# A change to a kernel

A Trainium2 kernel in raw Bass. Each change is traced through the code before it is run; then its result is given, and at the end why.

## The inputs

From the reference program:

~~~python
kernel_name = 'mk_prb_d1_jaxref_r2_76ea37'
_drawn_inputs = setup_inputs
def setup_inputs(seed: int=0):
    np.random.seed(seed)
    _w = jnp.asarray
    def _L0_attn_setup():
        import jax, jax.numpy as jnp
        import numpy as np
        HEADS = 8
        KS = 4
        ST = 2
        key = jax.random.key(seed)
        k1, k2, k3, k4 = jax.random.split(key, 4)
        B, L, C = (8, 1024, 512)
        s = C ** (-0.5)
        x = jax.random.normal(k1, (B, L, C), dtype=jnp.float32)
        w_qkv = jax.random.normal(k2, (C, 3 * C), dtype=jnp.float32) * s
        w_out = jax.random.normal(k3, (C, C), dtype=jnp.float32) * s
        b_out = jax.random.normal(k4, (C,), dtype=jnp.float32)
        return {'x': x, 'w_qkv': w_qkv, 'w_out': w_out, 'b_out': b_out}
    _L0_attn_in = _L0_attn_setup()
    def _L0_ffn_setup():
        import jax, jax.numpy as jnp
        import numpy as np
        BLOCK = 16
        _GRID = jnp.array([0.0, 0.5, 1.0, 1.5, 2.0, 3.0, 4.0, 6.0], dtype=jnp.float32)
        _MID = jnp.array([0.25, 0.75, 1.25, 1.75, 2.5, 3.5, 5.0], dtype=jnp.float32)
        def fp4_quant_dequant(x):
            shape = x.shape
            xb = x.reshape(shape[:-1] + (shape[-1] // BLOCK, BLOCK))
            scale = jnp.max(jnp.abs(xb), axis=-1, keepdims=True) / 6.0
            scale = jnp.maximum(scale, jnp.float32(1e-12))
            xn = xb / scale
            idx = jnp.searchsorted(_MID, jnp.abs(xn))
            q = _GRID[idx] * jnp.sign(xn) * scale
            return q.reshape(shape)
        def fp4_linear(x, w):
            xq = fp4_quant_dequant(x)
            wq = fp4_quant_dequant(w)
            return jnp.einsum('bsk,nk->bsn', xq, wq)
        key = jax.random.key(seed)
        k1, k2, k3, k4 = jax.random.split(key, 4)
        H, I = (512, 1408)
        x = jax.random.normal(k1, (4, 2048, H), dtype=jnp.float32)
        w_gate = jax.random.normal(k2, (I, H), dtype=jnp.float32) * 0.02
        w_up = jax.random.normal(k3, (I, H), dtype=jnp.float32) * 0.02
        w_down = jax.random.normal(k4, (H, I), dtype=jnp.float32) * 0.02
        return {'x': x, 'w_gate': w_gate, 'w_up': w_up, 'w_down': w_down}
    _L0_ffn_in = _L0_ffn_setup()
    _d = {'L0_attn_x': _L0_attn_in['x'], 'L0_attn_w_qkv': _L0_attn_in['w_qkv'], 'L0_attn_w_out': _L0_attn_in['w_out'], 'L0_attn_b_out': _L0_attn_in['b_out'], 'L0_ffn_w_gate': _L0_ffn_in['w_gate'], 'L0_ffn_w_up': _L0_ffn_in['w_up'], 'L0_ffn_w_down': _L0_ffn_in['w_down']}
    _x0 = _d['L0_attn_x']
    _d['L0_attn_x'] = jax.random.normal(jax.random.fold_in(jax.random.key(seed), 1), (8, 1024, 512), dtype=_x0.dtype)
    del _x0
    return _d
def setup_inputs(seed=0):
    import zlib
    import numpy as np
    out = dict(_drawn_inputs(seed))
    spreads = {}
    factors = {}
    for name, (base, spread) in spreads.items():
        noise = np.random.default_rng([zlib.crc32(name.encode()), seed]).standard_normal(out[name].shape)
        drawn = base * np.exp(spread * noise) if base else spread * noise
        out[name] = jnp.asarray(drawn.astype(out[name].dtype))
    for name, factor in factors.items():
        out[name] = (out[name] * factor).astype(out[name].dtype)
    return out
~~~

## The kernel

This version passes the check below. Parts that the changes do not touch are left out, as marked.

~~~python
from contextlib import ExitStack
import numpy as np
import concourse.bass as bass
from concourse import mybir
ALU = mybir.AluOpType
ACT = mybir.ActivationFunctionType
F32 = mybir.dt.float32
F16 = mybir.dt.float16
I32 = mybir.dt.int32
AX = mybir.AxisListType
P = 128
B, L, C = 8, 1024, 512
HEADS = 8
DH = C // HEADS
FF = 1408
KC = C // P
FC = FF // P
TPB = L // P
NT = B * TPB
QB = 16
XB = C // QB
HB = FF // QB
BLK = 32
WIN = 4
NWIN = L // BLK + 1
# ... lines 26 to 30 left out
W_TOP = 2.0 ** 13
QKV_GAIN = 2.0 ** -19
# ... lines 33 to 40 left out
def constants():
    t = np.arange(P) % BLK
    s = np.arange(BLK)
    pt, ps = t[:, None] // 2, s[None, :] // 2
    first = np.where((ps == pt - 1) | (ps == pt), 0.0, NEG)
    second = np.where((ps == pt) | (ps == pt + 1), 0.0, NEG)
# ... lines 47 to 53 left out
    count = np.full((P, 3), 2.0)
    count[:2, 0] = 1.0
    count[P - 2:, 2] = 1.0
    small = np.concatenate([masks.reshape(P, -1), valid.reshape(P, -1), count], 1).astype(np.float32)
    return small, np.eye(P, dtype=np.float16)
LOOP = B - 2
# ... lines 60 to 66 left out
def follow(steps, do, b, looped=False):
    for step in steps.split():
        c = b + step.count("+") - step.count("'")
        if (looped or "*" not in step) and (not isinstance(c, int) or 0 <= c < B):
            do[step[0]](c, int(step[1:].strip("+'*")))
def batches(engine, first, second, do):
# ... lines 73 to 78 left out
    follow(second, do, B - 2)
    follow(first, do, B - 1)
    follow(second, do, B - 1)
    follow(first, do, B)
def since(engine, sem, count):
    if not isinstance(count, int) or count > 0:
        engine.wait_ge(sem, count)
def attention(nc, x, w_qkv, w_out, b_out, w_gate, w_up, w_down, small, ident, part, normed, ready, late, idn, wsc):
    NQKV = 3 * C
    with ExitStack() as ctx:
        def sb(name, shape, dt=F32):
            return ctx.enter_context(nc.sbuf_tensor(name, shape, dt))
        def sem(name):
            return ctx.enter_context(nc.semaphore(name))
        space = late[:, :, :, :, :].rearrange("p u a n j -> p (u a n j)")
        sizes = [2 * KC * NQKV, 2 * KC * L, 2 * TPB * C, 2 * 4 * C]
        ends = [sum(sizes[:n]) for n in range(5)]
        wq = space[:, ends[0]:ends[1]].rearrange("p (a k n) -> p a k n", a=2, k=KC)
        xt = space[:, ends[1]:ends[2]].rearrange("p (a k n) -> p a k n", a=2, k=KC)
        xb = space[:, ends[2]:ends[3]].bitcast(F32).rearrange("p (t c) -> p t c", t=TPB)
        xn = space[:, ends[3]:ends[4]].bitcast(F32).rearrange("p (t c) -> p t c", t=4)
# ... lines 100 to 106 stand in the diff
        mv = sb("mv", [P, TPB, 2])
        st = sb("st", [P, TPB, 6])
        ln = sb("ln", [P, TPB, 3])
        xh = sb("xh", [P, 4, 2, C], F16)
        qk = sb("qk", [P, 2 * KC, L])
        v = sb("v", [P, TPB, C])
        qke = sb("qke", [P, 2 * KC, NWIN, WIN])
        ve = sb("ve", [P, C])
        sm = sb("sm", [P, 3, 2, HEADS, BLK])
        mx = sb("mx", [P, 3, 2, HEADS])
        rs = sb("rs", [P, 3, 2, HEADS])
        rv = sb("rv", [P, 3, 2, HEADS])
        pw = sb("pw", [P, HEADS, BLK])
        pt = sb("pt", [P, HEADS, P])
        ot = sb("ot", [P, KC, L])
        oe = sb("oe", [P, KC, NWIN, WIN])
        oh = sb("oh", [P, 4, 2, KC, P], F16)
        res = sb("res", [P, 4, C])
        raw = sb("raw", [P, 3, C])
        wm = sb("wm", [P, C])
        wh = sb("wh", [P, 2, C], F16)
        wt = sb("wt", [P, 2, 4, P], F16)
# ... lines 129 to 146 stand in the diff
        tr_done, tr_out = sem("tr_done"), sem("tr_out")
        qkv_done, qkv_out, packed = sem("qkv_done"), sem("qkv_out"), sem("packed")
        ve_in = sem("ve_in")
        s_done, masked, maxed, shifted, exped = sem("s_done"), sem("masked"), sem("maxed"), sem("shifted"), sem("exped")
        summed, inverse, weighed = sem("summed"), sem("inverse"), sem("weighed")
        scaled, p_done, p_turned = sem("scaled"), sem("p_done"), sem("p_turned")
        pv_done, o_out, o_edge, o_full, o_hi, o_lo = (sem("pv_done"), sem("o_out"), sem("o_edge"), sem("o_full"),
                                                      sem("o_hi"), sem("o_lo"))
        proj_done, biased, final = sem("proj_done"), sem("biased"), sem("final")
        pt_zero = sem("pt_zero")
        held = [sem(f"held_{e}") for e in ("dve", "pe", "pool", "sp")]
# ... lines 158 to 166 left out
        f = {n: sem(f"f_{n}") for n in ("maxima", "scales", "nudged", "inverse", "gained", "scaled", "rounder", "lifted",
# ... lines 168 to 183 left out
        def chunk(n):
            v = ot[:, :, :].rearrange("p c t -> p (c t)")
            return v[:, n % 2 * 4 * C:(n % 2 + 1) * 4 * C].rearrange("p (n k) -> p n k", n=4)
        def q_use(n):
            return 12 * (n // 8) + n % 8
        def v_use(i):
            return 12 * (i // 4) + 8 + i % 4
        @block.sync
        def _(sp):
            for q, n in per_batch.items():
                sp.sem_inc(q, n)
            for q in (*stored, *kept, *r_in, *f_in):
# ... lines 196 to 203 stand in the diff
                sp.dma_start(xb[:, i, :], x_t[b * TPB + i]).then_inc(x_in[i], 16)
            def keep(b, i):
                sp.wait_ge(xn_done, at(b, TPB, i))
                hold(sp, held[3])
                sp.dma_start(normed_t[b * TPB + i], xn[:, i % 4, :]).then_inc(kept[i % 4], 16)
            def edge_values(b, i):
                sp.wait_ge(qkv_out, at(b, QKV, v_use(i)))
                sp.wait_ge(pv_done, at(b, ATT, turn[EDGE] - ATT))
                hold(sp, held[3])
                for r in (0, 1, BLK - 2, BLK - 1):
                    n = 4
# ... lines 215 to 217 left out
                    sp.dma_start(ve[to:to + WIN * (n - 1) + 1:WIN, :],
                                 v[r:r + BLK * (n - 1) + 1:BLK, i, :]).then_inc(ve_in, 16)
            def residual(b, i):
                sp.wait_ge(stored[i % 4], 16 * at(b, 2, i // 4 - 1))
                hold(sp, held[3])
                sp.dma_start(res[:, i % 4, :], x_t[b * TPB + i]).then_inc(r_in[i % 4], 16)
            def store(b, i):
                sp.wait_ge(final, at(b, TPB, i))
                hold(sp, held[3])
                sp.dma_start(part_t[b * TPB + i], res[:, i % 4, :]).then_inc(stored[i % 4], 16)
            def load_unit(b, j):
# ... lines 229 to 233 left out
            def keep_unit(b, j):
# ... lines 235 to 237 left out
            def load_maxima(b, n):
                if isinstance(b, int) and b == 0:
# ... lines 240 to 245 left out
                        to = chunk(n)[:, 0:size, :]
                    else:
                        src = c[:, 4 * g * P:(4 * g + size) * P].rearrange("(r p) k -> p r k", p=P)
                        to = chunk(n)[:, :, 0:size * P]
                    sp.dma_start(to, src).then_inc(m_in[n % 2], 16)
            def load_ready(b, n):
                if isinstance(b, int) and b == B - 1:
                    if n == 0:
                        sp.wait_ge(qkv_done, at(b, QKV, QKV - 1))
                        for q in kept:
                            sp.wait_ge(q, 16 * at(b, 2, 1))
# ... lines 257 to 291 stand in the diff
                hold(pool, held[2])
                pool.tensor_scalar(ln[:, r, 0], mv[:, r, 1], EPS, None, ALU.add).then_inc(ln_step, 1)
                pool.wait_ge(ln_step, at(b, 4, 2 * g))
                pool.tensor_tensor(ln[:, r, 1], ln[:, r, 0], sc[:, 8:12], ALU.pow).then_inc(ln_step, 1)
                pool.wait_ge(ln_step, at(b, 4, 2 * g + 1))
                hold(pool, held[2])
                pool.tensor_scalar(ln[:, r, 2], ln[:, r, 1], XN_GAIN, None, ALU.mult).then_inc(ln_done, 1)
            def low(b, i):
                pool.wait_ge(xhi_done, at(b, TPB, i))
                pool.tensor_tensor(xh[:, i % 4, 1, :], xn[:, i % 4, :], xh[:, i % 4, 0, :],
                                   ALU.subtract).then_inc(xlo_done, 1)
            def add_bias(b, i):
                pool.wait_ge(r_in[i % 4], 16 * at(b, 2, i // 4))
                pool.tensor_tensor(res[:, i % 4, :], res[:, i % 4, :],
                                   bias[:, 1 if 0 < i < TPB - 1 else (0 if i == 0 else 2), :],
                                   ALU.add).then_inc(biased, 1)
            def shift(b, a):
                pool.wait_ge(maxed, at(b, ATT, a))
                pool.tensor_tensor(sm[:, a % 3], sm[:, a % 3], mx[:, a % 3].unsqueeze(3).to_broadcast([P, 2, HEADS, BLK]),
                                   ALU.subtract).then_inc(shifted, 1)
            def weigh(b, a):
                pool.wait_ge(weighed, at(b, ATT, a))
                pool.tensor_tensor(sm[:, a % 3], sm[:, a % 3], rv[:, a % 3].unsqueeze(3).to_broadcast([P, 2, HEADS, BLK]),
                                   ALU.mult).then_inc(scaled, 1)
# ... lines 316 to 318 left out
            def out_low(b, i):
                pool.wait_ge(o_hi, at(b, TPB, i))
                pool.tensor_tensor(oh[:, i % 4, 1], ot[:, :, i * P:(i + 1) * P], oh[:, i % 4, 0],
                                   ALU.subtract).then_inc(o_lo, 1)
            def scale_unit(b, j):
                v = raw[:, j % 3, :].rearrange("p (n q) -> p n q", q=QB)
                pool.wait_ge(f["inverse"], at(b, PER, j))
                pool.tensor_tensor(v, v, bs[:, j % 2, 2].unsqueeze(2).to_broadcast([P, XB, QB]),
                                   ALU.mult).then_inc(f["scaled"], 1)
            def value_unit(b, j):
                v = raw[:, j % 3, :].rearrange("p (n q) -> p n q", q=QB)
                pool.wait_ge(f["rounded"], at(b, PER, j))
                pool.wait_ge(f["gained"], at(b, PER, j))
                pool.tensor_tensor(v, v, bs[:, j % 2, 3].unsqueeze(2).to_broadcast([P, XB, QB]),
                                   ALU.mult).then_inc(f["valued"], 1)
            def all_tops(b, n):
                if isinstance(b, int) and b == 0:
                    for n in range(2):
                        pool.wait_ge(m_top, n + 1)
# ... lines 338 to 350 stand in the diff
            def link(ins):
# ... lines 352 to 388 stand in the diff
                dve.bn_stats(st[:, i, :], xb[:, i, :]).then_inc(stats, 1)
                dve.wait_ge(stats, at(b, TPB, i))
                hold(dve, held[0])
                dve.bn_aggr(mv[:, i, :], st[:, i, :]).then_inc(mv_done, 1)
            def mask_scores(b, a):
                kind = 1 if order[a] == EDGE else 0
                dve.wait_ge(s_done, at(b, ATT, a))
                dve.wait_ge(p_done, at(b, ATT, a - 3))
                half = HEADS // 2 * BLK
                dve.tensor_tensor(sm[:, a % 3].rearrange("p w (e h) s -> p w e (h s)", e=2),
                                  sps[:, :, 0:half].unsqueeze(1).to_broadcast([P, 2, 2, half]),
# ... lines 400 to 402 left out
                dve.tensor_reduce(mx[:, a % 3], sm[:, a % 3], AX.X, ALU.max).then_inc(maxed, 1)
            def sums(b, a):
                kind = 1 if order[a] == EDGE else 0
                dve.wait_ge(exped, at(b, ATT, a))
                dve.tensor_reduce(rs[:, a % 3], sm[:, a % 3], AX.X, ALU.add).then_inc(summed, 1)
# ... lines 408 to 410 left out
                dve.tensor_tensor(rv[:, a % 3], rs[:, a % 3], valid[:, kind], ALU.mult).then_inc(weighed, 1)
            def turn_weights(b, a):
                dve.wait_ge(p_done, at(b, ATT, a))
                dve.wait_ge(pv_done, at(b, ATT, a - 1))
                for j in range(P // BLK):
                    r = slice(j * BLK, (j + 1) * BLK)
                    last = dve.transpose(pt[r, :, r], pw[r])
                last.then_inc(p_turned, 1)
            def pack_edges(b, g):
# ... lines 420 to 423 left out
                dve.tensor_copy(qke[:, :, j, 2:4], src[:, :, :, 0:2]).then_inc(packed, 1)
                j = slice(16 * g + 1, 16 * g + 17)
                dve.tensor_copy(qke[:, :, j, 0:2], src[:, :, :, BLK - 2:BLK]).then_inc(packed, 1)
            def add_edges(b, i):
                o = ot[:, :, i * P:(i + 1) * P].rearrange("p c (j t) -> p c j t", t=BLK)
                dve.wait_ge(o_out, at(b, ATT, max(turn[i], turn[EDGE])))
                dve.tensor_tensor(o[:, :, :, 0:2], o[:, :, :, 0:2], oe[:, :, 4 * i:4 * i + 4, 2:4],
                                  ALU.add).then_inc(o_edge, 1)
                dve.tensor_tensor(o[:, :, :, BLK - 2:BLK], o[:, :, :, BLK - 2:BLK],
                                  oe[:, :, 4 * i + 1:4 * i + 5, 0:2], ALU.add).then_inc(o_full, 1)
            def finish(b, i):
                dve.wait_ge(proj_done, at(b, TPB, i))
                dve.wait_ge(biased, at(b, TPB, i))
                dve.scalar_tensor_tensor(res[:, i % 4, :], prj[:, :], sc[:, 5:6], res[:, i % 4, :],
                                         ALU.mult, ALU.add).then_inc(final, 1)
            def normalize(b, i):
# ... lines 440 to 442 left out
                dve.tensor_scalar(xn[:, i % 4, :], xb[:, i, :], mv[:, i, 0:1], ln[:, i, 2:3],
                                  ALU.subtract, ALU.mult).then_inc(xn_done, 1)
            def unit_scales(b, j):
# ... lines 446 to 448 left out
                dve.tensor_reduce(m[:, 0], raw[:, j % 3, :].rearrange("p (n q) -> p n q", q=QB), AX.X, ALU.max,
                                  apply_absolute_value=True).then_inc(f["maxima"], 1)
                dve.wait_ge(f["maxima"], at(b, PER, j))
                dve.tensor_scalar(m[:, 1], m[:, 0], 1.0 / 6.0, 1e-12, ALU.mult, ALU.max).then_inc(f["scales"], 1)
                dve.wait_ge(f["scales"], at(b, PER, j))
                dve.tensor_scalar(m[:, 2], m[:, 1], NUDGE, None, ALU.mult).then_inc(f["nudged"], 1)
                dve.tensor_scalar(m[:, 3], m[:, 1], wsc[:, 6:7] if j % 3 < 2 else wsc[:, 7:8], -SCALE_TOP,
                                  ALU.mult, ALU.mult).then_inc(f["gained"], 1)
                dve.wait_ge(f["nudged"], at(b, PER, j))
                dve.reciprocal(m[:, 2], m[:, 2]).then_inc(f["inverse"], 1)
            def round_unit(b, j):
# ... lines 460 to 463 left out
                dve.scalar_tensor_tensor(v, wm[:, :], ROUND_MIN, v, ALU.max, ALU.subtract).then_inc(f["rounded"], 1)
            def low_unit(b, j):
                dve.wait_ge(f["high"], at(b, PER, j))
                dve.tensor_tensor(wh[:, 1], raw[:, j % 3, :], wh[:, 0], ALU.subtract).then_inc(f["low"], 1)
            def maxima(b, n):
                if isinstance(b, int) and b == 0:
# ... lines 470 to 472 left out
                    dve.tensor_reduce(tops[:, n:n + 1], v, AX.XY, ALU.max, apply_absolute_value=True)\
                        .then_inc(m_done, 1)
            def unit_gains(b, n):
                if isinstance(b, int) and b == 0:
                    dve.wait_ge(m_done, 9)
                    dve.tensor_reduce(wsc[:, 0:1], tops[:, 0:6], AX.X, ALU.max).then_inc(m_top, 1)
                    dve.tensor_reduce(wsc[:, 1:2], tops[:, 6:9], AX.X, ALU.max).then_inc(m_top, 1)
                    dve.wait_ge(m_all, 2)
                    dve.tensor_scalar(wsc[:, 0:2], wsc[:, 2:4], 1.0 / 6.0, 1e-12, ALU.mult, ALU.max).then_inc(m_step, 1)
                    dve.wait_ge(m_step, 1)
                    dve.tensor_scalar(wsc[:, 2:4].bitcast(I32), wsc[:, 0:2].bitcast(I32), 0x7F800000, None,
                                      ALU.bitwise_and).then_inc(m_step, 1)
                    dve.wait_ge(m_step, 2)
                    dve.reciprocal(wsc[:, 6:8], wsc[:, 2:4]).then_inc(m_step, 1)
                    dve.tensor_scalar(wsc[:, 4:5], wsc[:, 2:3], SCALE_TOP ** -2 / XN_GAIN, None,
# ... lines 488 to 512 stand in the diff
                act.activation(xh[:, i % 4, 0, :], xn[:, i % 4, :], ACT.Copy).then_inc(xhi_done, 1)
            def turned(b, i):
                act.wait_ge(tr_done, at(b, TPB, i))
                act.wait_ge(qkv_done, at(b, QKV, v_use(i) // 12 * 12 + 11 - QKV))
                act.activation(xt[:, :, :, i * P:(i + 1) * P], trp[:, :, :, :], ACT.Copy).then_inc(tr_out, 1)
            def qk_out(b, n):
                g, c = divmod(n, 8)
                act.wait_ge(qkv_done, at(b, QKV, q_use(n)))
                act.wait_ge(s_done, at(b, ATT, turn[4 * g + 3] - ATT))
                act.wait_ge(packed, at(b, 4, 2 * g + 1 - 4))
                act.activation(qk[:, c, g * 512:(g + 1) * 512], acc[c % 2][:, :], ACT.Copy,
                               scale=QKV_GAIN).then_inc(qkv_out, 1)
            def v_out(b, i):
# ... lines 526 to 528 left out
                act.activation(v[:, i, :], acc[i % 2][:, :], ACT.Copy, scale=QKV_GAIN).then_inc(qkv_out, 1)
            def exponential(b, a):
                act.wait_ge(shifted, at(b, ATT, a))
                act.activation(sm[:, a % 3], sm[:, a % 3], ACT.Exp, scale=sc[:, 4:5]).then_inc(exped, 1)
            def attended(b, a):
                act.wait_ge(pv_done, at(b, ATT, a))
                if order[a] == EDGE:
                    act.wait_ge(o_full, at(b, TPB, -1))
                    dst, src = oe[:, :, 0:NWIN - 1, :], ops[:, :, :].rearrange("p c (n t) -> p c n t", t=WIN)
# ... lines 538 to 540 left out
                act.activation(dst, src, ACT.Copy).then_inc(o_out, 1)
            def out_high(b, i):
                act.wait_ge(o_full, at(b, TPB, i))
                act.wait_ge(o_edge, at(b, TPB, i))
                act.wait_ge(proj_done, at(b, TPB, i - 4))
                act.activation(oh[:, i % 4, 0], ot[:, :, i * P:(i + 1) * P], ACT.Copy).then_inc(o_hi, 1)
            def unit_rounder(b, j):
                act.wait_ge(f["scaled"], at(b, PER, j))
                act.wait_ge(f["rounded"], at(b, PER, j - 1))
                act.activation(wm[:, :], raw[:, j % 3, :], ACT.Abs, scale=ROUND_Y).then_inc(f["rounder"], 1)
            def high_unit(b, j):
                act.wait_ge(f["valued"], at(b, PER, j))
                act.wait_ge(f["turned"], at(b, PER, j - 1))
                act.activation(wh[:, 0], raw[:, j % 3, :], ACT.Copy).then_inc(f["high"], 1)
            def unit_out(b, j):
# ... lines 556 to 569 stand in the diff
                pe.wait_ge(xlo_done, at(b, TPB, i))
                pe.wait_ge(tr_out, at(b, TPB, i - 1))
                for part_ in range(2):
                    for k in range(KC):
                        last = pe.transpose(trp[:, part_, k, :], xh[:, i % 4, part_, k * P:(k + 1) * P], idn[:, :])
                last.then_inc(tr_done, 1)
            def three_products(out, pairs):
                n = 3 * len(pairs)
                at = 0
                for (a_hi, a_lo), (b_hi, b_lo) in pairs:
                    for lhsT, rhs in ((a_hi, b_hi), (a_hi, b_lo), (a_lo, b_hi)):
# ... lines 581 to 583 left out
            def project_qk(b, n):
# ... lines 585 to 588 left out
                three_products(acc[c % 2][:, :], [((wq[:, 0, k, cols], wq[:, 1, k, cols]),
                                                   (xt[:, 0, k, tok], xt[:, 1, k, tok]))
                                                  for k in range(KC)]).then_inc(qkv_done, 1)
            def project_v(b, i):
                pe.wait_ge(qkv_out, at(b, QKV, v_use(i) - 2))
                tok = slice(i * P, (i + 1) * P)
                three_products(acc[i % 2][:, :], [((xt[:, 0, k, tok], xt[:, 1, k, tok]),
                                                   (wq[:, 0, k, 2 * C:], wq[:, 1, k, 2 * C:]))
                                                  for k in range(KC)]).then_inc(qkv_done, 1)
            def scores(b, a):
# ... lines 599 to 605 left out
                for h in range(HEADS):
                    r = slice(DH * (h % 2), DH * (h % 2) + DH)
                    for j in range(P // BLK):
                        if tile == EDGE:
                            q = qke[r, h // 2, 8 * j:8 * j + 8, :].rearrange("p n t -> p (n t)")
                            k = qke[r, KC + h // 2, 8 * j:8 * j + 8, :].rearrange("p n t -> p (n t)")
                        else:
                            t = slice(tile * P + j * BLK, tile * P + (j + 1) * BLK)
                            q, k = qk[r, h // 2, t], qk[r, KC + h // 2, t]
# ... lines 615 to 617 left out
            def attend(b, a):
                tile = order[a]
                vals = ve[:, :] if tile == EDGE else v[:, tile, :]
# ... lines 621 to 626 left out
                for h in range(HEADS):
                    last = pe.matmul(ops[DH * (h % 2):DH * (h % 2) + DH, h // 2, :],
                                     vals[:, h * DH:(h + 1) * DH], pt[:, h % 2 * (HEADS // 2) + h // 2, :],
                                     start=True, stop=True)
                last.then_inc(pv_done, 1)
            def project_out(b, i):
                pe.wait_ge(o_lo, at(b, TPB, i))
                pe.wait_ge(final, at(b, TPB, i - 1))
                three_products(prj[:, :], [((oh[:, i % 4, 0, k], oh[:, i % 4, 1, k]),
                                                   (wo[:, 0, k], wo[:, 1, k])) for k in range(KC)]).then_inc(proj_done, 1)
            def turn_unit(b, j):
                pe.wait_ge(f["low"], at(b, PER, j))
                pe.wait_ge(f["out"], at(b, PER, j - 1))
                for a in range(2):
# ... lines 641 to 656 stand in the diff
            return ctx.enter_context(nc.sbuf_tensor(name, shape, dt))
        def sem(name):
            return ctx.enter_context(nc.semaphore(name))
        xr = sb("xr", [P, 2, C])
        xm = sb("xm", [P, C])
        xs = sb("xs", [P, 2, 4, XB])
        xg = sb("xg", [P, 2, 4])
        xh = sb("xh2", [P, 2, C], F16)
        xt = sb("xt2", [P, 2, 2, KC, P], F16)
        sg = sb("sg", [P, 2, 512])
        hv = sb("hv", [P, 2, FF])
# ... lines 668 to 672 left out
        pr = sb("pr", [P, 2, C])
        fo = sb("fo", [P, 2, C])
# ... lines 675 to 679 left out
        xq = {n: sem(f"x_{n}") for n in ("maxima", "scales", "nudged", "inverse", "top", "power", "unit", "gained",
                                         "gains", "scaled", "rounder", "lifted", "rounded", "valued", "high", "low")}
        hq = {n: sem(f"h_{n}") for n in ("maxima", "scales", "nudged", "inverse", "top", "power", "unit", "gained",
                                         "gains", "scaled", "rounder", "lifted", "rounded", "valued", "high", "low")}
# ... lines 684 to 692 left out
        def steps(engine, step):
# ... lines 694 to 700 left out
        def early(i):
            return not isinstance(i, int) or i < NT - 2
        held = [sem(f"fheld_{e}") for e in ("dve", "pe", "pool", "sp")]
        @block.sync
        def _(sp):
# ... lines 706 to 714 left out
            def step(i, k):
# ... lines 716 to 721 left out
                elif not isinstance(i, int) or i > 0:
                    store(i - 2, 1)
            steps(sp, step)
# ... lines 725 to 732 left out
        def _(pool):
            def scale(q, v, s, i):
                since(pool, q["inverse"], i + 1)
                pool.tensor_tensor(blocks(v), blocks(v), spread(s[2]), ALU.mult).then_inc(q["scaled"], 1)
            def value(q, v, s, i, count=None):
                since(pool, q["rounded"], i + 1 if count is None else count)
                pool.tensor_tensor(blocks(v), blocks(v), spread(s[3]), ALU.mult).then_inc(q["valued"], 1)
            def low(q, v, h, i):
                since(pool, q["high"], i + 1)
                pool.tensor_tensor(h[:, 1], v, h[:, 0], ALU.subtract).then_inc(q["low"], 1)
            def xsc(k):
                return [xs[:, k, n, :] for n in range(4)]
            def scale_hidden(t, k, n):
                lo, size = PARTS[n]
                scale(hq, hv[:, k, lo:lo + size], [hs[:, m, lo // QB:(lo + size) // QB] for m in range(4)], t * 2 + n)
            hsc = [hs[:, n, :] for n in range(4)]
            for i in (0, 1):
                scale(xq, xr[:, i, :], xsc(i), i)
# ... lines 751 to 753 left out
            def step(i, k):
# ... lines 755 to 757 left out
                if early(i):
                    scale(xq, xr[:, k, :], xsc(k), t + 2)
# ... lines 760 to 763 left out
                if not (isinstance(i, int) and t == NT - 1):
                    scale_hidden(t + 1, 1 - k, 0)
            steps(pool, step)
        @block.vector
        def _(dve):
            def block_scales(q, v, s, least, i):
                dve.tensor_reduce(s[0], blocks(v), AX.X, ALU.max, apply_absolute_value=True).then_inc(q["maxima"], 1)
                since(dve, q["maxima"], i + 1)
                dve.tensor_scalar(s[1], s[0], 1.0 / 6.0, least, ALU.mult, ALU.max).then_inc(q["scales"], 1)
                since(dve, q["scales"], i + 1)
                dve.tensor_scalar(s[2], s[1], NUDGE, None, ALU.mult).then_inc(q["nudged"], 1)
                since(dve, q["nudged"], i + 1)
                dve.reciprocal(s[2], s[2]).then_inc(q["inverse"], 1)
            def row_gain(q, s, g, gain, i):
                dve.tensor_reduce(g[:, 0:1], s[1], AX.X, ALU.max).then_inc(q["top"], 1)
# ... lines 779 to 783 left out
                dve.tensor_tensor(g[:, 3:4], g[:, 1:2], gain, ALU.mult).then_inc(q["gains"], 1)
                since(dve, q["unit"], i + 1)
                dve.tensor_scalar(s[3], s[1], g[:, 2:3], -SCALE_TOP, ALU.mult, ALU.mult).then_inc(q["gained"], 1)
            def rounded(q, v, m, i):
# ... lines 788 to 790 left out
                dve.scalar_tensor_tensor(v, m, ROUND_MIN, v, ALU.max, ALU.subtract).then_inc(q["rounded"], 1)
# ... lines 792 to 806 left out
            def hidden(t, k, f):
# ... lines 808 to 810 left out
                dve.scalar_tensor_tensor(hv[:, k, lo:lo + n], acc[2 * u + 1][:, 0:n], xg[:, k, 3:4], sg[:, u, 0:n],
                                         ALU.mult, ALU.mult).then_inc(h_done, 1)
            def finish(i, k):
# ... lines 814 to 816 left out
                dve.scalar_tensor_tensor(fo[:, k, :], dps[k][:, :], hg[:, k, 3:4], pr[:, k, :],
                                         ALU.mult, ALU.add).then_inc(final, 1)
# ... lines 819 to 825 left out
            def step(i, k):
                t = i + k
                last = isinstance(i, int) and t == NT - 1
# ... lines 829 to 836 left out
                elif not isinstance(i, int) or i > 0:
# ... lines 838 to 845 left out
            steps(dve, step)
            finish(NT - 2, 1)
        @block.scalar
        def _(act):
            def rounder(q, v, m, i):
                since(act, q["scaled"], i + 1)
                act.activation(m, v, ACT.Abs, scale=ROUND_Y).then_inc(q["rounder"], 1)
# ... lines 853 to 855 left out
            def high(q, v, h, i):
                since(act, q["valued"], i + 1)
                act.activation(h[:, 0], v, ACT.Copy).then_inc(q["high"], 1)
            def silu(i, k, f):
# ... lines 860 to 862 left out
                act.activation(sg[:, u, 0:n], acc[2 * u][:, 0:n], ACT.Silu, scale=xg[:, k, 3:4]).then_inc(silu_done, 1)
            def x_out_(i, k):
                since(act, x_turned, i + 1)
                act.activation(xt[:, k].rearrange("p a b c -> p (a b) c"), trp[0][:, :, :], ACT.Copy).then_inc(x_out, 1)
            def h_out_(i, n):
                lo, m = TURNS[n]
                since(act, h_turned, i * 3 + (n + 1))
                act.activation(ht[:, lo:lo + m, :], trp[(1 + n) % 2][:, 0:m, :], ACT.Copy).then_inc(h_out, 1)
# ... lines 871 to 879 left out
            def step(i, k):
# ... lines 881 to 885 left out
                last = isinstance(i, int) and t == NT - 1
# ... lines 887 to 901 left out
            steps(act, step)
        @block.tensor
        def _(pe):
            def turn_x(i, k):
                since(pe, xq["low"], i + 1)
                for a in range(2):
                    for c in range(KC):
                        last = pe.transpose(trp[0][:, a * KC + c, :], xh[:, a, c * P:(c + 1) * P], idn[:, :])
                last.then_inc(x_turned, 1)
            def turn_h(i, n):
                lo, m = TURNS[n]
                since(pe, hq["low"], i + 1)
                if n == 1:
                    since(pe, x_out, i + 2 if not (isinstance(i, int) and i > NT - 2) else NT)
# ... lines 916 to 921 left out
            def gate_up(t, k, f):
# ... lines 923 to 927 left out
                for c in range(KC):
# ... lines 929 to 935 left out
                    pe.matmul(g, x_lo, g_hi, start=False, stop=(c == KC - 1))
                    last = pe.matmul(w, x_lo, u_hi, start=False, stop=(c == KC - 1))
# ... lines 938 to 954 left out
            def step(i, k):
                t = i + k
                last = isinstance(i, int) and t == NT - 1
# ... lines 958 to 966 left out
            steps(pe, step)
def build(nc, x, w_qkv, w_out, b_out, w_gate, w_up, w_down, small, ident, out):
    part = nc.dram_tensor("attended", (B * L, C), F32).ap()
    normed = nc.dram_tensor("normed", (B * L, C), F32).ap()
    ready = nc.dram_tensor("ready", (UNITS, P, 2, 4, P), F16).ap()
    with (nc.sbuf_tensor("late", [P, UNITS, 2, 4, P], F16) as late, nc.sbuf_tensor("idn", [P, P], F16) as idn,
          nc.sbuf_tensor("wsc", [P, 8], F32) as wsc):
        attention(nc, x, w_qkv, w_out, b_out, w_gate, w_up, w_down, small, ident, part, normed, ready, late, idn, wsc)
        feed_forward(nc, normed, part, late, idn, wsc, out)
_INS = ["L0_attn_x", "L0_attn_w_qkv", "L0_attn_w_out", "L0_attn_b_out", "L0_ffn_w_gate", "L0_ffn_w_up", "L0_ffn_w_down"]
def kernel(**inputs):
# ... lines 978 to 985 left out
    out = nc.dram_tensor("out", (B, L, C), F32, kind="ExternalOutput").ap()
# ... lines 987 to 989 left out
~~~

## The check

Each version is built for the chip and then run in the instruction-level simulator with its race detector on. The run must end, and the outputs must be finite and agree with the reference within bounds. A version can fail by a data race, a semaphore race, a deadlock, NaN or inf, wrong values, a read of memory that it has not written, or a refusal by the build. The simulator fills memory that was never written with NaN and refuses most reads of bytes that still belong to an earlier tile. The race detector takes semaphore waits and drains, with what follows from them, as order. Queue order serves between TensorE's matmuls and transposes, except in the row-tile case below; on another engine it does not order a compute instruction's write after an earlier compute instruction's read, whatever the distance. It also counts as data races, when nothing orders them, two engines on one PSUM bank and 32-partition quadrant, reads included; two matmuls from different row tiles of one tiling mode into one bank and quadrant; and two Pool instructions in which different Q7 cores both read or both write the same 16 partitions, the cores being counted from each operand's start partition. A wait on an engine's compute instruction covers its earlier compute instructions. Most reads of SBUF or PSUM bytes last written under another tensor's name are refused, padding included.

## Change 1, to the kernel above

~~~diff
--- before.py
+++ after.py
@@ -100,7 +100,7 @@
         wo = sb("wo", [P, 2, KC, C], F16)
         cst = sb("cst", [P, NSMALL])
         bias = sb("bias", [P, 3, C])
-        sc = sb("sc", [P, 16])
+        sc = sb("sc", [P, 20])
         mask = cst[:, 0:4 * BLK].rearrange("p (v w s) -> p v w s", v=2, w=2)
         valid = cst[:, 4 * BLK:4 * BLK + 4 * HEADS].rearrange("p (v w h) -> p v w h", v=2, w=2)
         count = cst[:, NSMALL - 3:NSMALL]
@@ -129,18 +129,18 @@
         bs = sb("bs", [P, 2, 4, XB])
         tops = sb("tops", [P, 9])
         wqs = qk[:, :, :].rearrange("p a b -> p (a b)")[:, 0:KC * NQKV].rearrange("p (k n) -> p k n", k=KC)
-        wos = v[:, :, :].rearrange("p a b -> p (a b)")[:, 0:KC * C].rearrange("p (k n) -> p k n", k=KC)
+        wos = res[:, :, :]
         acc = [ctx.enter_context(nc.psum_tensor(f"acc{i}", [P, 512], F32)) for i in range(2)]
         trp = ctx.enter_context(nc.psum_tensor("trp", [P, 2, KC, P], F16))
         wtr = ctx.enter_context(nc.psum_tensor("wtr", [P, 2, 4, P], F16))
         prj = ctx.enter_context(nc.psum_tensor("prj", [P, 512], F32))
         sps = ctx.enter_context(nc.psum_tensor("sps", [P, 2, 512], F32))
         ops = ctx.enter_context(nc.psum_tensor("ops", [P, KC, P], F32))
-        w_in, o_in, c_in, b_in = sem("w_in"), sem("o_in"), sem("c_in"), sem("b_in")
+        w_in, o_in, c_in, b_in = [sem(f"w_in{k}") for k in range(KC)], sem("o_in"), sem("c_in"), sem("b_in")
         w_max, w_all, setup, w_hi, w_ready = sem("w_max"), sem("w_all"), sem("setup"), sem("w_hi"), sem("w_ready")
         e_zero, ve_zero, half_set, bias_set, gains = (sem("e_zero"), sem("ve_zero"), sem("half_set"),
                                                       sem("bias_set"), sem("gains"))
-        wq_gained, wo_gained = sem("wq_gained"), sem("wo_gained")
+        wq_max = sem("wq_max")
         x_in = [sem(f"x_in{i}") for i in range(TPB)]
         stats, mv_done, ln_step, ln_done = sem("stats"), sem("mv_done"), sem("ln_step"), sem("ln_done")
         xn_done, xhi_done, xlo_done = sem("xn_done"), sem("xhi_done"), sem("xlo_done")
@@ -196,8 +196,6 @@
                 sp.sem_inc(q, 16 * 2)
             for q in x_in:
                 sp.sem_inc(q, 16)
-            sp.dma_start(wqs, w_qkv.rearrange("(k p) n -> p k n", p=P)).then_inc(w_in, 16)
-            sp.dma_start(wos, w_out.rearrange("(k p) n -> p k n", p=P)).then_inc(o_in, 16)
             def load(b, i):
                 sp.wait_ge(xn_done, at(b, TPB, i - TPB))
                 hold(sp, held[3])
@@ -257,35 +255,38 @@
                         sp.wait_ge(f_kept, at(LOOP - 1, 16 * PER, 16 * PER - 1))
                     u = slice(3 * n, 3 * n + 3)
                     sp.dma_start(late[:, u], ready[u].rearrange("u p a n j -> p u a n j")).then_inc(late_in, 16)
-            sp.wait_ge(e_zero, 2)
-            sp.dma_start(ve[0:2, :], oe[0:2, :, :, :].rearrange("p a b c -> p (a b c)")[:, 0:C]).then_inc(ve_zero, 16)
+            def first_edge(b, n):
+                if isinstance(b, int) and b == 0:
+                    sp.wait_ge(e_zero, 2)
+                    sp.wait_ge(w_ready, KC + 1)
+                    sp.dma_start(ve[0:2, :], oe[0:2, :, :, :].rearrange("p a b c -> p (a b c)")[:, 0:C])\
+                        .then_inc(ve_zero, 16)
             batches(sp,
                     "l0+ l1+ l2+ l3+ s3' r6' S3'* s4' r7' Z6' Z7' S4'* s5' r0 Z8' Z9' k0+ k1+ k2+ k3+ S5'* s6' r1 Z10' "
                     "e4 s7' r2 e5 e6",
                     "L0* l4+ l5+ l6+ l7+ L1* r3 e7 L2* Z0 Z1 k4+ k5+ k6+ k7+ M0+ M1+ M2+ M3+ M4+ M5+ M6+ M7+ M8+ "
-                    "S0* L3* e0+ e1+ S1* s0 r4 Z2 Z3 L4* s1 e2+ S2* s2 r5 Z4 Z5 e3+ L5*",
+                    "W2+ S0* L3* e0+ e1+ S1* s0 r4 Z2 Z3 L4* s1 e2+ S2* s2 r5 Z4 Z5 e3+ L5*",
                     {"l": load, "k": keep, "e": edge_values, "r": residual, "s": store,
-                     "L": load_unit, "S": keep_unit, "M": load_maxima, "Z": load_ready})
+                     "L": load_unit, "S": keep_unit, "M": load_maxima, "Z": load_ready,
+                     "W": first_edge})
             sp.wait_ge(late_in, 16 * UNITS // 3)
             for q in (*stored, *kept):
                 sp.wait_ge(q, 16 * at(B - 1, 2, 1))
             sp.wait_ge(ve_in, at(B - 1, 16 * 4 * TPB, 16 * 4 * TPB - 1))
         @block.gpsimd
         def _(pool):
-            steps = [0]
-            def link(ins):
-                steps[0] += 1
-                ins.then_inc(w_all, 1)
-                pool.wait_ge(w_all, steps[0])
             pool.dma_start(cst[:, :], small).then_inc(c_in, 16)
             pool.dma_start(idn[:, :], ident).then_inc(c_in, 16)
             for n in range(3):
                 pool.dma_start(bias[:, n, :], b_out.rearrange("(a n) -> a n", a=1).to_broadcast([P, C]))\
                     .then_inc(b_in, 16)
-            pool.wait_ge(w_max, 1)
-            link(pool.partition_all_reduce(sc[:, 1:2], sc[:, 0:1], P, bass.bass_isa.ReduceOp.max))
-            pool.wait_ge(w_max, 2)
-            link(pool.partition_all_reduce(sc[:, 3:4], sc[:, 2:3], P, bass.bass_isa.ReduceOp.max))
+            def all_max(b, n):
+                if isinstance(b, int) and b == 0:
+                    pool.wait_ge(w_max, n)
+                    pool.partition_all_reduce(sc[:, 2 * n - 1:2 * n], sc[:, 2 * n - 2:2 * n - 1], P,
+                                              bass.bass_isa.ReduceOp.max).then_inc(w_all, 1)
+                    if n == 2:
+                        pool.wait_ge(bias_set, 3)
             def root(b, g):
                 r = slice(4 * g, 4 * g + 4)
                 pool.wait_ge(mv_done, at(b, TPB, 4 * g + 3))
@@ -338,13 +339,12 @@
                         pool.partition_all_reduce(wsc[:, 2 + n:3 + n], wsc[:, n:n + 1], P,
                                                   bass.bass_isa.ReduceOp.max).then_inc(m_all, 1)
             pool.wait_ge(half_set, 1)
-            pool.wait_ge(bias_set, 3)
             batches(pool,
-                    "o5' s0 w0 X4'* b5' V5'* o6' s1 w1 X5'* b6' r0+ o7' s2 l0+ l1+ w2 l2+ l3+ b7' s3 w3 b0",
-                    "s4 w4 b1 V0* s5 w5 X0* b2 r1+ V1* s6 l4+ l5+ w6 o0 X1* o1 l6+ l7+ V2* T0+ s7 o2 o3 w7 X2* b3 V3* "
+                    "o5' s0 w0 X4'* b5' V5'* o6' s1 w1 X5'* b6' r0+ W1+ o7' s2 l0+ l1+ w2 l2+ l3+ b7' s3 w3 b0",
+                    "s4 w4 b1 V0* s5 w5 X0* b2 r1+ V1* s6 l4+ l5+ w6 o0 X1* o1 l6+ l7+ V2* W2+ T0+ s7 o2 o3 w7 X2* b3 V3* "
                     "s8 w8 b4 X3* o4 V4*",
                     {"r": root, "l": low, "b": add_bias, "s": shift, "w": weigh, "o": out_low,
-                     "V": scale_unit, "X": value_unit, "T": all_tops})
+                     "V": scale_unit, "X": value_unit, "T": all_tops, "W": all_max})
         @block.vector
         def _(dve):
             steps = [0]
@@ -352,37 +352,52 @@
                 steps[0] += 1
                 ins.then_inc(setup, 1)
                 dve.wait_ge(setup, steps[0])
-            dve.wait_ge(w_in, 16)
-            dve.tensor_reduce(sc[:, 0:1], wqs, AX.XY, ALU.max, apply_absolute_value=True).then_inc(w_max, 1)
-            dve.wait_ge(o_in, 16)
-            dve.tensor_reduce(sc[:, 2:3], wos, AX.XY, ALU.max, apply_absolute_value=True).then_inc(w_max, 1)
             dve.memset(sc[:, 8:12], -0.5).then_inc(half_set, 1)
-            dve.memset(pt[:, :, :], 0.0).then_inc(pt_zero, 1)
-            dve.memset(qke[:, :, :, :], 0.0).then_inc(e_zero, 1)
-            dve.memset(oe[:, :, :, :], 0.0).then_inc(e_zero, 1)
-            dve.wait_ge(c_in, 32)
-            dve.wait_ge(b_in, 48)
-            for n in range(3):
-                dve.tensor_scalar(bias[:, n, :], bias[:, n, :], count[:, n:n + 1], None, ALU.mult).then_inc(bias_set, 1)
-            for n in (1, 3):
+            def weight_gain(n):
                 dve.wait_ge(w_all, (n + 1) // 2)
                 link(dve.tensor_scalar(sc[:, n:n + 1], sc[:, n:n + 1], 1e-30, None, ALU.max))
                 link(dve.tensor_scalar(sc[:, 11 + n:12 + n].bitcast(I32), sc[:, n:n + 1].bitcast(I32),
                                        0x7F800000, None, ALU.bitwise_and))
                 link(dve.reciprocal(sc[:, n:n + 1], sc[:, 11 + n:12 + n]))
                 link(dve.tensor_scalar(sc[:, n:n + 1], sc[:, n:n + 1], W_TOP, None, ALU.mult))
-            link(dve.tensor_tensor(sc[:, 4:5], sc[:, 12:13], sc[:, 12:13], ALU.mult))
-            link(dve.tensor_scalar(sc[:, 4:5], sc[:, 4:5], 2.0 ** -8 * C ** -0.5, None, ALU.mult))
-            link(dve.tensor_tensor(sc[:, 5:6], sc[:, 12:13], sc[:, 14:15], ALU.mult))
-            dve.tensor_scalar(sc[:, 5:6], sc[:, 5:6], 2.0 ** -4 / W_TOP, None, ALU.mult).then_inc(gains, 1)
-            for k in range(KC):
-                dve.tensor_scalar(wqs[:, k], wqs[:, k], sc[:, 1:2], None, ALU.mult).then_inc(wq_gained, 1)
-                dve.tensor_scalar(wos[:, k], wos[:, k], sc[:, 3:4], None, ALU.mult).then_inc(wo_gained, 1)
-            for k in range(KC):
-                dve.wait_ge(w_hi, 2 * k + 1)
-                dve.tensor_tensor(wq[:, 1, k], wqs[:, k], wq[:, 0, k], ALU.subtract).then_inc(w_ready, 1)
-                dve.wait_ge(w_hi, 2 * k + 2)
-                dve.tensor_tensor(wo[:, 1, k], wos[:, k], wo[:, 0, k], ALU.subtract).then_inc(w_ready, 1)
+            def weights(b, n):
+                if not isinstance(b, int) or b != 0:
+                    return
+                if n == 0:
+                    for k in range(KC):
+                        dve.wait_ge(w_in[k], 16)
+                        dve.tensor_reduce(sc[:, 16 + k:17 + k], wqs[:, k], AX.X, ALU.max,
+                                          apply_absolute_value=True).then_inc(wq_max, 1)
+                    dve.wait_ge(wq_max, KC)
+                    dve.tensor_reduce(sc[:, 0:1], sc[:, 16:20], AX.X, ALU.max).then_inc(w_max, 1)
+                if n == 1:
+                    weight_gain(1)
+                    dve.tensor_tensor(sc[:, 4:5], sc[:, 12:13], sc[:, 12:13], ALU.mult).then_inc(gains, 1)
+                    dve.wait_ge(gains, 1)
+                    dve.tensor_scalar(sc[:, 4:5], sc[:, 4:5], 2.0 ** -8 * C ** -0.5, None, ALU.mult).then_inc(gains, 1)
+                    for k in range(KC):
+                        dve.wait_ge(w_hi, k + 1)
+                        dve.scalar_tensor_tensor(wq[:, 1, k], wqs[:, k], sc[:, 1:2], wq[:, 0, k],
+                                                 ALU.mult, ALU.subtract).then_inc(w_ready, 1)
+                if n == 2:
+                    dve.wait_ge(o_in, 16)
+                    dve.tensor_reduce(sc[:, 2:3], wos, AX.XY, ALU.max, apply_absolute_value=True).then_inc(w_max, 1)
+                    dve.memset(pt[:, :, :], 0.0).then_inc(pt_zero, 1)
+                    dve.memset(qke[:, :, :, :], 0.0).then_inc(e_zero, 1)
+                    dve.memset(oe[:, :, :, :], 0.0).then_inc(e_zero, 1)
+                    dve.wait_ge(c_in, 32)
+                    dve.wait_ge(b_in, 48)
+                    for m in range(3):
+                        dve.tensor_scalar(bias[:, m, :], bias[:, m, :], count[:, m:m + 1], None,
+                                          ALU.mult).then_inc(bias_set, 1)
+                    weight_gain(3)
+                    link(dve.tensor_tensor(sc[:, 5:6], sc[:, 12:13], sc[:, 14:15], ALU.mult))
+                    dve.tensor_scalar(sc[:, 5:6], sc[:, 5:6], 2.0 ** -4 / W_TOP, None, ALU.mult).then_inc(gains, 1)
+                    dve.wait_ge(w_hi, KC + 1)
+                    dve.scalar_tensor_tensor(wo[:, 1], wos, sc[:, 3:4], wo[:, 0],
+                                             ALU.mult, ALU.subtract).then_inc(w_ready, 1)
+                    dve.wait_ge(gains, 3)
+                    dve.wait_ge(pt_zero, 1)
             def statistics(b, i):
                 dve.wait_ge(x_in[i], 16 * at(b, 1, 0))
                 dve.wait_ge(xn_done, at(b, TPB, i - TPB))
@@ -488,25 +503,29 @@
                                       ALU.mult).then_inc(m_step, 1)
                     dve.tensor_scalar(wsc[:, 5:6], wsc[:, 3:4], SCALE_TOP ** -2, None, ALU.mult).then_inc(m_step, 1)
                     dve.wait_ge(m_step, 5)
-            dve.wait_ge(gains, 1)
-            dve.wait_ge(pt_zero, 1)
             batches(dve,
-                    "f3' m0 w8' O3'* u0 f4' R4'* d6' A5'* m1 w0 O4'* t0+ t1+ u1 f5' R5'* t2+ t3+ d7' "
-                    "m2 w1 O5'* n0+ n1+ u2 f6' n2+ n3+ m3 w2 g1 u3 f7'",
+                    "f3' m0 w8' O3'* u0 f4' R4'* d6' A5'* m1 w0 O4'* t0+ t1+ u1 f5' R5'* t2+ t3+ W0+ d7' "
+                    "m2 w1 O5'* n0+ n1+ u2 f6' n2+ n3+ W1+ m3 w2 g1 u3 f7'",
                     "m4 w3 u4 A0* m5 w4 t4+ t5+ u5 R0* t6+ t7+ A1* m6 w5 O0* n4+ n5+ u6 d0 R1* d1 n6+ n7+ A2* "
-                    "M0+ M1+ M2+ M3+ M4+ M5+ M6+ M7+ M8+ G0+ m7 w6 O1* d2 d3 g0+ u7 f0 R2* A3* "
+                    "W2+ M0+ M1+ M2+ M3+ M4+ M5+ M6+ M7+ M8+ G0+ m7 w6 O1* d2 d3 g0+ u7 f0 R2* A3* "
                     "m8 w7 f1 O2* u8 d4 f2 R3* d5 A4*",
                     {"t": statistics, "n": normalize, "m": mask_scores, "u": sums, "w": turn_weights, "g": pack_edges,
                      "d": add_edges, "f": finish, "A": unit_scales, "R": round_unit, "O": low_unit,
-                     "M": maxima, "G": unit_gains})
+                     "M": maxima, "G": unit_gains, "W": weights})
         @block.scalar
         def _(act):
-            act.wait_ge(w_in, 16)
             for k in range(KC):
-                act.wait_ge(wq_gained, k + 1)
-                act.activation(wq[:, 0, k], wqs[:, k], ACT.Copy).then_inc(w_hi, 1)
-                act.wait_ge(wo_gained, k + 1)
-                act.activation(wo[:, 0, k], wos[:, k], ACT.Copy).then_inc(w_hi, 1)
+                act.dma_start(wqs[:, k], w_qkv[k * P:(k + 1) * P, :]).then_inc(w_in[k], 16)
+            act.dma_start(wos, w_out.rearrange("(k p) n -> p k n", p=P)).then_inc(o_in, 16)
+            def weights_high(b, n):
+                if isinstance(b, int) and b == 0:
+                    act.wait_ge(setup, 4 * n)
+                    if n == 1:
+                        for k in range(KC):
+                            act.activation(wq[:, 0, k], wqs[:, k], ACT.Copy, scale=sc[:, 1:2]).then_inc(w_hi, 1)
+                    else:
+                        act.activation(wo[:, 0], wos, ACT.Copy, scale=sc[:, 3:4]).then_inc(w_hi, 1)
+                    act.wait_ge(gains, 1 + n)
             def high(b, i):
                 act.wait_ge(xn_done, at(b, TPB, i))
                 act.wait_ge(tr_done, at(b, TPB, i - 4))
@@ -556,14 +575,13 @@
                 act.wait_ge(f["turned"], at(b, PER, j))
                 act.wait_ge(f_kept, at(b, 16 * PER, 16 * j - 1))
                 act.activation(wt[:, :, :, :], wtr[:, :, :, :], ACT.Copy).then_inc(f["out"], 1)
-            act.wait_ge(gains, 1)
             batches(act,
                     "h5' o7' e0 q8 T3'* q9 q10 H4'* B5'* h6' o8' e1 q11 T4'* q12 q13 H5'* "
-                    "h7' o0 x0+ e2 x1+ q14 T5'* q15 x2+ x3+ r0+ v4 o1 e3 r1+ v5 r2+ v6 r3+ v7",
-                    "o2 e4 q0+ q1+ q2+ q3+ B0* o3 e5 q4+ q5+ H0* B1* o4 e6 x4+ x5+ h0 q6+ T0* h1 q7+ x6+ x7+ v0+ H1* B2* "
+                    "h7' o0 x0+ e2 x1+ q14 T5'* q15 x2+ x3+ W1+ r0+ v4 o1 e3 r1+ v5 r2+ v6 r3+ v7",
+                    "o2 e4 q0+ q1+ q2+ q3+ B0* o3 e5 q4+ q5+ H0* B1* o4 e6 x4+ x5+ h0 q6+ T0* h1 q7+ x6+ x7+ v0+ H1* B2* W2+ "
                     "o5 e7 h2 h3 T1* v1+ H2* r4+ B3* o6 e8 v2+ r5+ r6+ h4 v3+ T2* H3* r7+ B4*",
                     {"x": high, "r": turned, "q": qk_out, "v": v_out, "e": exponential, "o": attended, "h": out_high,
-                     "B": unit_rounder, "H": high_unit, "T": unit_out})
+                     "B": unit_rounder, "H": high_unit, "T": unit_out, "W": weights_high})
         @block.tensor
         def _(pe):
             def turn_rows(b, i):
@@ -641,16 +659,19 @@
                     for n in range(4):
                         last = pe.transpose(wtr[:, a, n, :], wh[:, a, n * P:(n + 1) * P], idn[:, :])
                 last.then_inc(f["turned"], 1)
-            pe.wait_ge(w_ready, 2 * KC)
+            def weights_ready(b, n):
+                if isinstance(b, int) and b == 0:
+                    pe.wait_ge(w_ready, KC + n - 1)
+                    if n == 2:
+                        pe.wait_ge(ve_zero, 16)
             pe.wait_ge(c_in, 32)
-            pe.wait_ge(ve_zero, 16)
             batches(pe,
                     "s0 a7' p4' q8 T3'* q9 q10 s1 a8' p5' q11 T4'* q12 q13 s2 a0 p6' q14 T5'* q15 t0+ v4 "
                     "s3 a1 p7' t1+ v5 t2+ v6 t3+ v7",
-                    "s4 a2 q0+ q1+ q2+ q3+ s5 a3 q4+ q5+ s6 a4 q6+ T0* q7+ v0+ s7 a5 p0 T1* v1+ p1 t4+ "
-                    "s8 a6 v2+ t5+ p2 t6+ v3+ T2* p3 t7+",
+                    "s4 a2 W1+ q0+ q1+ q2+ q3+ s5 a3 q4+ q5+ s6 a4 q6+ T0* q7+ v0+ s7 a5 p0 T1* v1+ p1 t4+ "
+                    "s8 a6 v2+ t5+ p2 t6+ v3+ T2* p3 t7+ W2+",
                     {"t": turn_rows, "q": project_qk, "v": project_v, "s": scores, "a": attend, "p": project_out,
-                     "T": turn_unit})
+                     "T": turn_unit, "W": weights_ready})
 def feed_forward(nc, normed, part, late, idn, wsc, out):
     with ExitStack() as ctx:
         def sb(name, shape, dt=F32):
~~~

### Trace

**Step 1. The hunks.**
- `sc` grows from 16 to 20 columns. `wos` moves from `v` to `res[:, :, :]`. `w_in` becomes four semaphores, `wq_max` is new, and `wq_gained` and `wo_gained` go.
- SP loses the two weight loads. The `ve[0:2]` fill becomes `first_edge`, step `W2+` after `M8+`.
- Pool loses `link`. The two all-reduces become `all_max`, steps `W1+` and `W2+`, and the `bias_set` wait moves into the second.
- DVE setup becomes `weights`, steps `W0+`, `W1+`, `W2+`. The in-place scaling of `wqs` and `wos` is replaced by a fused `scalar_tensor_tensor`.
- ACT issues the weight loads. `weights_high` at `W1+` and `W2+` makes the high halves with a scale operand.
- PE: `weights_ready` at `W1+` and `W2+` replaces the waits on `w_ready` and `ve_zero`.

**Step 2. Do the W steps run exactly once?** `follow` turns `W1+` at b = -1 into c = 0. Each function tests that b is the integer 0, as `load_maxima` does. At any other integer b, c is not 0; in the loop b is symbolic. The head of `batches` is left out, but `l0+` and `M0+` also need integer passes at -1 to give batch 0. So `link` counts 1 to 4 in DVE's W1 and 5 to 9 in W2, once.

**Step 3. Issue orders for b = -1** (steps with `'`, unmarked or starred drop out).
- DVE: t0-t3, W0, n0-n3, W1, t4-t7, n4-n7, W2, M0-M8, G0, g0.
- Pool: r0, W1, l0-l3, r1, l4-l7, W2, T0.
- ACT: x0-x3, W1, r0-r3, q0-q5 with x4, x5, q6, q7, x6, x7, v0, W2, v1, and so on.
- PE: t0-t3, W1, q0-q7, v0 and the rest, W2.
- SP: l0-l3, k0-k3, l4-l7, k4-k7, M0-M8, W2, e0-e3.

**Step 4. Does the first round deadlock?** DVE's W0 waits only for the loads `w_in[k]` and for `wq_max` 4, then sets `w_max` 1. Pool's r0 needs the statistics, which precede W0. Its W1 needs `w_max` 1 and sets `w_all` 1. DVE's n0-n3 need Pool's r0. ACT's x0-x3 need n0-n3, then W1 waits `setup` 4. DVE's `weight_gain(1)` needs `w_all` 1 and gives `setup` 4. DVE then raises `gains` to 2 and waits `w_hi` 1 to 4, which ACT gives before its own wait `gains` 2. No cycle.

**Step 5. And the second?** ACT reaches W2 after q7, x7 and v0. Those need PE past `w_ready` 4 (DVE's W1), and n4-n7, which precede DVE's W2. Pool reaches W2 after l7, which needs x7, before ACT's W2. DVE's W2 sets `w_max` 2 and `bias_set` 3 before it waits `w_all` 2. Pool waits `bias_set` 3 only after its reduce, so neither blocks the other. `weight_gain(3)` lifts `setup` to 8, releasing ACT, whose count is `4 * n` = 8. DVE lifts `gains` to 3 before waiting `w_hi` 5. ACT gives `w_hi` 5, then waits `gains` 3. Closed.

**Step 6. SP and PE at the end of that pass.** SP's M steps may need DVE's `m_done` (those wait lines are left out). DVE's M steps follow its W2, which needs nothing from SP's M or W. SP then sees `e_zero` 2 and `w_ready` 5 and fills `ve`. PE's W2 waits `w_ready` 5 and `ve_zero` 16 after t7. PE has by then issued everything that ACT, Pool and DVE need for their W2, so this wait holds back only what PE issues after it.

**Step 7. `wqs` in `qk`: can ACT's `qk_out` overwrite it while DVE still reads?** `wqs` covers 6144 of 8192 columns, so q0 to q5 hit it. `qk_out(0, 0)` waits `qkv_done` from a product that PE issues after `w_ready` 4. The fourth increment is DVE's last low half, which covers its earlier reduces. ACT's high reads are covered through `w_hi` 4. The loads are covered by `w_in[k]`. `pe.wait_ge(w_ready, KC + n - 1)` closes it.

**Step 8. `wos` in `res`: is the first residual load ordered?** `residual(0, 0)` only waits `stored`, pre-incremented, so on its own it would pass at once. It is `r0`, unmarked, first run for batch 0 in the pass at b = 0; `r3` at b = -1 is skipped. SP has by then passed `sp.wait_ge(w_ready, KC + 1)`. The fifth increment is the `wo` low half, after DVE waited `w_hi` 5 and `o_in` 16. The DMA write, both DVE reads and the ACT read all come before. That new line suffices for the reuse.

**Step 9. ACT reads of its own loads.** Issuing a DMA from ACT orders nothing; the Trainium skill's DMA page says the ordering is the completion semaphore. ACT does not wait `w_in`, but `setup` 4 follows DVE's waits on all four, and `setup` 8 follows `o_in`. Each chunk has its own semaphore, so two loads in flight do not share a count.

**Step 10. `sc` within DVE.** The VectorE page warns that queue order does not make a same-engine read-after-write safe. Columns 16-19 are read after `wq_max` 4. The gain steps are linked. `sc[:, 4:5]` is rewritten after `gains` 1. The final `sc[:, 5:6]` is first read by `finish`, after `gains` 3. The exponential's `sc[:, 4:5]` is covered by ACT's `gains` 2. Columns 12 and 14 are linked before use.

**Step 11. Waits that left with removed blocks.** DVE's mask and `valid` need `c_in` 32: waited in W2, before batch 0's first mask. Pool's `bias`: `bias_set` 3 in W2, before b0. `half_set` stays ahead of `root`. The memsets of `pt`, `qke`, `oe` are followed by `link` waits on DVE, covering them before g0, and `gains` 3 on ACT covers `oe` before `attended`. The SP read of `oe` ends before PE passes `ve_zero`. Pool's dropped `w_all` waits: the Pool instructions right behind the reduces touch `xn`, `xh` and `wsc`, not `sc[:, 0:4]`, the second reduce uses other columns than the first, and every operand starts at partition 0, so cores keep their own partitions. `root` reads only columns 8-11.

**Step 12. Values and operands.** The gain is a power of two (exponent mask, reciprocal, times 2^13), so scaling in the fused form is exact: high is the fp16 of w·g, low is w·g minus high, as before. A per-partition scale on ACTIVATE is what the ScalarE page allows. Shapes: `wos`, `wo[:, 0]` and `wo[:, 1]` are all [128, 4, 512]; `wqs[:, k]` is [128, 1536] to [128, 1].

**Step 13. Space.** `sc` gains 16 bytes. With `late` at 33 units, the printed buffers sum to about 206,976 of about 212,800 bytes, over 5 KiB free. Semaphores rise by two net.

**Step 14. Weighing.** No cycle, race or unwritten read was found. The riskiest new access is the residual DMA into `res` over `wos`; `sp.wait_ge(w_ready, KC + 1)` closes it. Left-out lines of `batches` and `hold` are the remaining doubt. The forecast is a pass.

Verdict before the run: it passes the check (chance of passing: 88 in 100).

### Result

The version passed the check.

## Why change 1 passed

A near version failed with a data race:

~~~text
RaceCondition: Single-core race (core 0)
WRITE(v) without proper synchronization with prior op READ(v) which is DVE instruction #41, but this WRITE is only synchronized with DVE instructions through #40.
Prior Instruction I-1590 : DVE TensorReduce wait:S[o_in]>=16 out=[dt.float32@sc_set+2:[[20, 128], [1, 1]]] in=[dt.float32@v_set:[[4096, 128], [512, 4], [1, 512]]] op=AluOpType.max axis=AxisListType.XY apply_absolute_value=True  update:S[w_max]++1
Current Instruction I-2777 : ACT Activation wait:S[ve_in]>=64 out=[dt.float32@v_set:[[4096, 128], [1, 512]]] in=[dt.float32@acc0_set:[[512, 128], [1, 512]], 0, 0.0000019073486328125, 0] func=ActivationFunctionType.Copy  update:S[qkv_out]++1
~~~

From that version to this one:

~~~diff
--- before.py
+++ after.py
@@ -130,5 +130,5 @@
         tops = sb("tops", [P, 9])
         wqs = qk[:, :, :].rearrange("p a b -> p (a b)")[:, 0:KC * NQKV].rearrange("p (k n) -> p k n", k=KC)
-        wos = v[:, :, :].rearrange("p a b -> p (a b)")[:, 0:KC * C].rearrange("p (k n) -> p k n", k=KC)
+        wos = res[:, :, :]
         acc = [ctx.enter_context(nc.psum_tensor(f"acc{i}", [P, 512], F32)) for i in range(2)]
         trp = ctx.enter_context(nc.psum_tensor("trp", [P, 2, KC, P], F16))
@@ -259,4 +259,5 @@
                 if isinstance(b, int) and b == 0:
                     sp.wait_ge(e_zero, 2)
+                    sp.wait_ge(w_ready, KC + 1)
                     sp.dma_start(ve[0:2, :], oe[0:2, :, :, :].rearrange("p a b c -> p (a b c)")[:, 0:C])\
                         .then_inc(ve_zero, 16)
~~~

The place most likely to break is the storage of `wos`, because `W2+` now runs late. On ACT, `v0+` stands before `W2+`, and on DVE `W2+` comes after `n7+`.

In the near version `wos` still lay in `v`. Its message pairs DVE's `TensorReduce` over `v` (wait `o_in`, update `w_max`) with an ACT Copy from `acc0` into `v`, likely batch 0's `v0`. That write was synchronized with DVE only through #40, and the reduce is #41. The rule, from the message and the stated check: separate engines need a wait that covers the earlier read.

Two lines differ. `wos = res[:, :, :]` takes the weights out of `v_out`'s way. `sp.wait_ge(w_ready, KC + 1)` stands on SP before its `r0` load, the first later write to `res`. The fifth `w_ready` increment comes from the final `wo` low-half subtract. Before it DVE waited `o_in` 16 and `w_hi` 5, so the load, the ACT read and both DVE reads are done.

In the original kernel setup came before `batches`, and PE's `w_ready` wait of `2 * KC` stood before any product, so `v_out` came after every use of `wos`. Keeping `res` without the new wait was not run.

On a chip. No chip run of this version is shown, and a pass in the simulator leaves that open.

The trace in hindsight. Step 8 decided it: `r0` follows `W2+` on SP, and `w_ready` 5 covers every use of `wos`. It does not say that leaving `wos` in `v` would race with `v0+`, which the near message shows.

Recounted: five `w_ready`, three `gains` and nine `setup` increments; 206,976 bytes printed, leaving about 5,800 of about 212,800; two more semaphores.

Step 7 names `q0` to `q5`; `q8` to `q13` also hit `wqs`, later in the same queues and behind the same wait.

Steps 2, 3, 6 and 14 lean on left-out lines (the head of `batches`, `hold`, the waits of `load_maxima`); the pass settles those doubts for the simulator.

To carry over. When one-time setup moves from before a pipelined schedule into it, check each engine's step order for the first write to every buffer that setup borrows, and find the wait that covers setup's last read.
